# A change to a kernel

A Trainium2 kernel in raw Bass. Each change is traced through the code before it is run; then its result is given, and at the end why.

## The inputs

The reference program's inputs, by name, type and shape:

~~~text
x: float32 [16, 128, 128]
ctx_1024: float32 [16, 128, 128]
fside_BxSx4_0: float32 [16, 128, 4]
mask_Bx1x1xS2_ik0: int32 [16, 1, 1, 128]
g_xattn: float32 [2]
g_ffn: float32 [2]
L0_xattn_Wq: float32 [1024, 128]
L0_xattn_bq: float32 [1024]
L0_xattn_Wk: float32 [1024, 128]
L0_xattn_bk: float32 [1024]
L0_xattn_Wv: float32 [1024, 128]
L0_xattn_bv: float32 [1024]
L0_xattn_Wo: float32 [128, 1024]
L0_xattn_bo: float32 [128]
L0_xattn_Wg: float32 [16, 8]
L0_xattn_bg: float32 [16]
L0_ffn_router_prob: float32 [4, 256, 4]
L0_ffn_norm_w: float32 [128]
L0_ffn_norm_b: float32 [128]
L0_ffn_q_w: float32 [128, 128]
L0_ffn_q_b: float32 [128]
L0_ffn_k_w: float32 [128, 128]
L0_ffn_k_b: float32 [128]
L0_ffn_v_w: float32 [128, 128]
L0_ffn_v_b: float32 [128]
L0_ffn_o_w: float32 [128, 128]
L0_ffn_o_b: float32 [128]
L1_xattn_Wq: float32 [128, 128]
L1_xattn_bq: float32 [128]
L1_xattn_Wk: float32 [128, 128]
L1_xattn_bk: float32 [128]
L1_xattn_Wv: float32 [128, 128]
L1_xattn_bv: float32 [128]
L1_xattn_Wo: float32 [128, 128]
L1_xattn_bo: float32 [128]
L1_xattn_rel_emb: float32 [257, 16]
L1_ffn_router_w: float32 [8, 128]
L1_ffn_router_b: float32 [8]
L1_ffn_W: float32 [8, 128, 256]
L1_ffn_V: float32 [8, 128, 256]
L1_ffn_W_out: float32 [8, 256, 128]
~~~

## The kernel

This version passes the check below. Parts that the changes do not touch are left out, as marked.

~~~python
import math
from contextlib import ExitStack
import numpy as np
import concourse.bass as bass
from concourse import mybir
F32 = mybir.dt.float32
I32 = mybir.dt.int32
U32 = mybir.dt.uint32
ALU = mybir.AluOpType
ACT = mybir.ActivationFunctionType
AX = mybir.AxisListType
B, S, D = 16, 128, 128
NH, DK = 16, 64
PAIRS = NH * DK // 128
NF, NPF = 8, 16
NC = S // NPF
EPS = 1e-5
GMIN = 1e-6
NEG = -1e30
# ... lines 20 to 26 left out
ROW = D + 3
LAST = B - 1
# ... lines 29 to 32 left out
def over_batches(eng, body, tail=1, head=1):
    for b in range(2 * head):
        body(b, b % 2, b, b // 2)
    with eng.Fori(head, B // 2 - tail) as it:
        body(it * 2, 0, None, it)
        body(it * 2 + 1, 1, None, it)
    for b in range(B - 2 * tail, B):
        body(b, b % 2, b, b // 2)
# ... lines 41 to 43 left out
        self.NS = slots
        self.dh = width
        self.nested = nested
# ... lines 47 to 58 left out
        self.s_qke = sem(f"s_qke_{name}")
# ... lines 60 to 62 left out
        self.s_Ve = sem(f"s_Ve_{name}")
# ... lines 64 to 67 left out
        self.s_h = sem(f"s_h_{name}")
        self.s_rs = sem(f"s_rs_{name}")
        self.s_rsr = sem(f"s_rsr_{name}")
        self.s_x = sem(f"s_x_{name}")
        self.s_w = sem(f"s_w_{name}")
        self.s_cst = sem(f"s_cst_{name}")
# ... lines 74 to 95 left out
def build_program(nc, A, out, stop=99):
    ctx = ExitStack()
    with ctx:
# ... lines 99 to 109 left out
        X = sb("X", [128, B, D])
        ident = sb("ident", [128, 128])
        gates = sb("gates", [128, 4])
# ... lines 113 to 130 left out
        Gc = [sb(f"Gc{i}", [128, NC, S]) for i in range(2)]
# ... lines 132 to 135 left out
        bq = sb("bq", [128, PAIRS])
# ... lines 137 to 146 left out
        hS = [sb(f"hS{i}", [128, 128]) for i in range(2)]
# ... lines 148 to 165 left out
        s_qk = sem("s_qk"); s_qke = sem("s_qke"); s_ke = sem("s_ke"); s_G = sem("s_G"); s_Ge = sem("s_Ge")
        s_V = sem("s_V"); s_Ve = sem("s_Ve"); s_st = sem("s_st"); s_mv = sem("s_mv"); s_var = sem("s_var")
        s_rstd = sem("s_rstd"); s_h = sem("s_h"); s_ctx = [sem("s_ctx0"), sem("s_ctx1")]
        s_rs = sem("s_rs")
        s_gd = [sem("s_gd0"), sem("s_gd1")]
        s_x1 = sem("s_x1")
        s_out = sem("s_out")
        NEST, REL = Stage(sem, "nest", 2, 16, True), Stage(sem, "rel", 4, 8, False)
# ... lines 174 to 177 left out
        def unit(i, shape):
            v = Eflat[:, 2048 * i:2048 * i + shape[0] * shape[1]]
            return v.rearrange("p (a m) -> p a m", a=shape[0])
# ... lines 181 to 187 stand in the diff
            st.hm = sb(f"hm_{n}", [128, heads])
        BM = [unit(2 + i, [NH, 128]) for i in range(2)]
        bias1 = unit(4, [NH, 128])
        mneg = unit(5, [B, 128])
        mrow = unit(6, [B, 128])
        valid = sb("valid", [128, B])
# ... lines 194 to 199 left out
        gob = valM[:, 12, :]
        gwide = valM[:, 13, :]
        nwT = sb("nwT", [128, 128]); nbT = sb("nbT", [128, 128])
        nwb = sb("nwb", [128, 2])
        wideT = sb("wideT", [128, 128])
        wide = sb("wide", [128, 128])
        xg = nc.dram_tensor("slot_rows", (SLOTS, ROW), F32).ap()
        blank = sb("blank", [128, ROW])
        Rows = Eflat[:, 6 * 2048:6 * 2048 + B * ROW].rearrange("p (n r) -> p n r", n=B)
# ... lines 209 to 218 left out
        base = tile(1)[:, 32:40]
# ... lines 220 to 229 left out
        token = tile(7)[:, 0:B]
        owner = tile(7)[:, B:2 * B]
        ustrict, ones = valM[:, 14, :], valM[:, 15, :]
# ... lines 233 to 238 left out
        m_w = sem("m_w"); m_st = sem("m_st"); m_mv = sem("m_mv"); m_rstd = sem("m_rstd"); m_h = sem("m_h")
# ... lines 240 to 248 left out
        GD = 16 * 8
        block = ctx.enter_context(nc.Block())
        def vjob(b, i):
            return 2 + i if isinstance(b, int) and b < 0 else b * 5 + (6 + i)
        def xrow(n):
# ... lines 254 to 260 stand in the diff
                pool.wait_ge(s_var, n + 1)
                nc.gpsimd.tensor_tensor(r[:, par:par + 1], r[:, par:par + 1], mhalf[:], ALU.pow).then_inc(s_rstd, 1)
            def residual(n, par):
                pool.wait_ge(st.s_tx, n + 1)
                nc.gpsimd.tensor_tensor(tmpx, tmpx, gob, ALU.add).then_inc(st.s_res, 1)
                pool.wait_ge(st.s_res, n * 2 + 1)
                nc.gpsimd.tensor_tensor(xrow(n), xrow(n), tmpx, ALU.add).then_inc(st.s_res, 1)
            def norm_bias(n, par):
                pool.wait_ge(st.s_Ve, st.job_of_h(n) + 1)
# ... lines 270 to 275 stand in the diff
                                        st.hm[:].unsqueeze(2).to_broadcast([128, heads, 128]), ALU.mult).then_inc(st.s_kz, 1)
            def bias(n, par):
# ... lines 278 to 294 stand in the diff
            else:
                for n in range(3):
                    std(n, n % 2, *std1)
                bias(0, 0)
                keys(0, 0)
            def body(b, par, known, it):
# ... lines 301 to 322 left out
                        route_scatter(pool, m_place)
            if st.nested:
                over_batches(pool, body, 2)
# ... lines 326 to 332 stand in the diff
                nc.scalar.activation(q2[par], bA[:, 0:128], ACT.Identity, bias=st.bq[:], scale=scale)
# ... lines 334 to 341 stand in the diff
                    b = b - 1
                u = b * st.NS + g
                act.wait_ge(st.s_T, u + 1)
                wait(act, st.s_Of, u - 1)
                nc.scalar.copy(PT[g % 2][:].rearrange("p j q -> p (j q)"), bP2[g % 2][:, :]).then_inc(st.s_Te, 1)
            def gated(n, par):
# ... lines 348 to 359 stand in the diff
                    at = st.at(g, par)
                    act.wait_ge(st.s_mx, u + 1)
                    if st.nested:
# ... lines 363 to 373 left out
                    m_score = None if st.nested else route_steps(par, known, it)[1]
                    if m_score is not None and g == 1:
                        route_row(act, m_score)
                    if st.nested and g == 0 and (known is None or known + 3 <= LAST):
# ... lines 378 to 406 stand in the diff
                V_.memset(spare[:, par:par + 1], 0.0)
                V_.bn_aggr(out2[:, par, :], six[:, par, :]).then_inc(s_mv, 1)
            def stats1(n, par):
                stats(n, par, xrow(n), st6, mv, st.s_st, st.s_mv)
            def norm1(n, par, dst, s_done):
                dve.wait_ge(st.s_rstd, n + 1)
                V_.tensor_scalar(dst, xrow(n), mv[:, par, 0:1], rstd[:, par:par + 1], ALU.subtract,
                                 ALU.mult).then_inc(s_done, 1)
            def inner_stats(n, par):
                if not isinstance(n, int) or n >= 2:
                    dve.wait_ge(st.s_tx, n - 1)
                norm1(n, par, h1[par], st.s_h1)
                dve.wait_ge(st.s_h1, n + 1)
                stats(n, par, h1[par], st62, mv2, st.s_st2, st.s_mv2)
            def inner_norm(n, par):
                dve.wait_ge(st.s_rstd2, n + 1)
                if not isinstance(n, int) or n >= 2:
                    dve.wait_ge(st.s_V, st.job_of_h(n - 2) + 1)
                V_.tensor_scalar(hS[par][:], h1[par], mv2[:, par, 0:1], rstd2[:, par:par + 1], ALU.subtract,
                                 ALU.mult).then_inc(st.s_h, 1)
            def evict_h(n, par, job):
                dve.wait_ge(st.s_V, job + 1)
                if not st.nested:
                    V_.tensor_copy(hTs[par][:], bV[:, 0:128]).then_inc(st.s_Ve, 1)
                    return
                V_.tensor_tensor(hTs[par][:], bV[:, 0:128], nwT[:], ALU.mult).then_inc(st.s_Ve, 1)
            def evict_v(par, job):
                dve.wait_ge(st.s_V, job + 1)
                V_.tensor_tensor(V2[par], bV[:, 0:128], st.bv[:], ALU.add).then_inc(st.s_Ve, 1)
            def evict_o(b, g, par):
# ... lines 437 to 441 left out
                dve.wait_ge(st.s_Of, b * NS + (g + 1))
                dve.wait_ge(st.s_rs, b * NS + (g + 1))
                w = 4 * st.dh
                V_.tensor_tensor(O2[:, w * g:w * g + w].rearrange("p (j d) -> p j d", j=4),
                                 bO[:, 0:w].rearrange("p (j d) -> p j d", j=4),
                                 rs[:, at, :].unsqueeze(2).to_broadcast([128, 4, st.dh]), ALU.mult).then_inc(st.s_Oe, 1)
            def evict_ot(n):
                dve.wait_ge(st.s_ot, n + 1)
                V_.tensor_copy(OT2, bY1[:, 0:128]).then_inc(st.s_ote, 1)
            def evict_y(n):
                dve.wait_ge(st.s_y, n + 1)
                if st.nested:
                    if not isinstance(n, int) or n >= 1:
                        dve.wait_ge(st.s_x, n)
                    V_.tensor_tensor(tmpy, bY1[:, 0:128], gwide, ALU.mult).then_inc(st.s_ye, 1)
                    dve.wait_ge(st.s_res, n * 2 + 2)
                    dve.wait_ge(st.s_ye, n + 1)
                    V_.tensor_tensor(xrow(n), xrow(n), tmpy, ALU.add).then_inc(st.s_x, 1)
                else:
# ... lines 461 to 463 left out
                    V_.tensor_tensor(xrow(n), xrow(n), st.bo[:], ALU.add).then_inc(st.s_x, 1)
            def invert(b, g, par):
# ... lines 466 to 470 left out
                dve.wait_ge(st.s_exp, b * NS + (g + 1))
                V_.reciprocal(rs[:, at, :], sums[:, at, :]).then_inc(st.s_rsr, 1)
                dve.wait_ge(st.s_rsr, b * NS + (g + 1))
                if st.nested:
                    reach = wide[:].rearrange("p (h d) -> p h d", d=st.dh)[:, 4 * g:4 * g + 4, 0]
                    V_.tensor_tensor(rs[:, at, :], rs[:, at, :], reach, ALU.mult).then_inc(st.s_rs, 1)
# ... lines 477 to 499 stand in the diff
                src = bS[g % 2][:, :].rearrange("p (j k) -> p j k", j=4)
                if not st.nested:
# ... lines 502 to 504 left out
                    V_.tensor_tensor(P4[g][:], src, BM[par][:, 4 * g:4 * g + 4, :], ALU.add).then_inc(st.s_add, 1)
                    dve.wait_ge(st.s_add, u + 1)
# ... lines 507 to 513 stand in the diff
                if st.nested:
                    if known not in (0, 1):
                        evict_o(b, -3, par)
                    top(b, 1, par)
                    if not first:
                        invert(b, -1, par)
                    if known not in (0, 1):
                        evict_ot(b - 2)
                    if three:
# ... lines 523 to 528 stand in the diff
                        evict_h(b + 2, par, st.job_of_h(b + 2))
                    if one:
                        top(b + 1, 0, 1 - par)
                    invert(b, 0, par)
                    if known not in (0, 1):
                        evict_y(b - 2)
                    if four:
# ... lines 536 to 541 stand in the diff
                    if g == 3 and not first:
                        evict_ot(b - 1)
                    if not (first and g < 3):
                        evict_o(b, g - 3, par)
# ... lines 546 to 565 left out
                    if m_place is not None and g == 0:
                        route_count(dve, m_place)
                    if m_place is not None and g == 1:
                        route_slots(dve, m_place)
                    if g == 3 and not first:
# ... lines 571 to 602 stand in the diff
            def job_h(n, par, job):
                pe.wait_ge(st.s_h, n + 1)
                wait(pe, st.s_Ve, job)
                nc.tensor.transpose(bV[:, 0:128], hS[par][:], ident[:]).then_inc(st.s_V, 1)
            def source(par):
                return hTs[par] if st.nested else ctxS[par]
            def job_v(n, par, job):
                wait(pe, st.s_Ve, job)
                mm(bV[:, 0:128], source(par)[:], st.W[2][:]).then_inc(st.s_V, 1)
            def job_qk(n, par, hjob, half):
                if st.nested:
                    pe.wait_ge(st.s_hb, n + 1)
                else:
                    pe.wait_ge(st.s_Ve, hjob + 1)
                if not st.nested:
                    pe.wait_ge(st.s_ctx[par], (half + 1) * 16)
                wait(pe, st.s_qke, n)
                mm(bA[:, 0:128], st.W[0][:], hTs[par][:])
                mm(bA[:, 128:256], st.W[1][:], source(par)[:]).then_inc(st.s_qk, 1)
            def job_s(b, g, par):
                u = b * NS + g
                if g == 0:
                    pe.wait_ge(st.s_kz, b + 1)
                wait(pe, st.s_exp if st.nested else st.s_add, u - 1)
                mm(bS[g % 2][:, :], q2[par], st.KZ[par][:, 4 * g:4 * g + 4, :].rearrange("p h k -> p (h k)")
                   ).then_inc(st.s_S, 1)
            def job_t(b, g, par):
# ... lines 630 to 639 left out
            def job_pv(b, g, par):
# ... lines 641 to 644 left out
                pe.wait_ge(st.s_Te, b * NS + (g + 1))
                wait(pe, st.s_Oe, b * NS + g)
                if g == 0:
                    pe.wait_ge(st.s_Ve, st.job_of_v(b) + 1)
# ... lines 649 to 652 left out
            def job_ot(n):
                pe.wait_ge(st.s_Oe, n * NS + NS)
                wait(pe, st.s_ye, n)
                nc.tensor.transpose(bY1[:, 0:128], O2, ident[:]).then_inc(st.s_ot, 1)
# ... lines 657 to 671 stand in the diff
                if st.nested:
                    job_s(b, 1, par)
                    if not first:
                        job_t(b, -1, par)
                    if known not in (0, 1):
                        job_ot(b - 2)
                    if not first:
# ... lines 679 to 684 stand in the diff
                    if known not in (0, 1):
                        job_y(b - 2)
                    if not first:
                        job_pv(b, -1, par)
                    if one:
# ... lines 690 to 695 stand in the diff
                    if one or g < 3:
                        job_s(*after(st, b, g, par, it)[:3])
                    if not (first and g == 0):
# ... lines 699 to 715 left out
                    if g == 1 and one:
                        job_v(b + 1, 1 - par, st.job_of_v(b + 1))
                    if g == 2 and two:
# ... lines 719 to 737 stand in the diff
            return due(3, it - 1), due(4, it - 2), due(5, it - 2), due(6, it - 3)
        def rows(m):
            return bass.ds(m * 2, 2)
# ... lines 741 to 745 left out
        def route_norm(dve, m):
            dve.wait_ge(m_rstd, m + 1)
            wait(dve, m_row, m)
            for j in range(2):
                nc.vector.tensor_scalar(hN[:, j, :], xrow(m * 2 + j), mv_r[:, j, 0:1], rstd_r[:, j:j + 1], ALU.subtract,
                                        ALU.mult).then_inc(m_h, 1)
        def route_evict(dve, m):
            dve.wait_ge(m_T, m + 1)
            nc.vector.tensor_copy(hR.rearrange("p n d -> p (n d)"), bA[:, 0:256]).then_inc(m_Te, 1)
        def route_scores(dve, m):
            dve.wait_ge(m_L, m + 1)
            nc.vector.tensor_tensor(scores, bA[:, 0:16].rearrange("p (n e) -> p n e", n=2),
                                    rb.unsqueeze(1).to_broadcast([128, 2, NE]), ALU.add).then_inc(m_Le, 1)
        def route_choose(dve, m):
# ... lines 760 to 776 left out
        def route_count(dve, m):
            V_ = nc.vector
            def then(ins, i):
                ins.then_inc(m_co, 1)
                dve.wait_ge(m_co, m * 6 + (i + 1))
            dve.wait_ge(m_pre, m + 1)
            then(V_.tensor_tensor(pos, bV[:, 0:16].rearrange("p (n e) -> p n e", n=2),
                                  base.unsqueeze(1).to_broadcast([128, 2, NE]), ALU.add), 0)
            V_.tensor_tensor(base, base, bV[:, 16:24], ALU.add).then_inc(m_pos, 1)
        def route_slots(dve, m):
# ... lines 787 to 801 left out
        def route_scatter(pool, m):
# ... lines 803 to 806 left out
            for n in (2 * m, 2 * m + 1):
                for k in range(2):
                    nc.gpsimd.indirect_dma_start(
                        out=xg, out_offset=bass.IndirectOffsetOnAxis(ap=slot_u[:, n, k:k + 1], axis=0),
                        in_=Rows[:, n, :], in_offset=None, bounds_check=SLOTS - 1, oob_is_err=False).then_inc(m_put, 16)
        def route_row(act, m):
            act.wait_ge(m_h, m * 2 + 2)
            nc.scalar.copy(Rows[:, rows(m), 0:D], hN).then_inc(m_row, 1)
        def route_transpose(pe, m, qk):
            pe.wait_ge(m_h, m * 2 + 2)
            pe.wait_ge(REL.s_qke, qk)
            wait(pe, m_Le, m)
            nc.tensor.transpose(bA[:, 0:128], hN[:, 0, :], ident[:])
            nc.tensor.transpose(bA[:, 128:256], hN[:, 1, :], ident[:]).then_inc(m_T, 1)
        def route_logits(pe, m):
            pe.wait_ge(m_Te, m + 1)
            nc.tensor.matmul(bA[:, 0:8], hR[:, 0, :], rwT, start=True, stop=True)
            nc.tensor.matmul(bA[:, 8:16], hR[:, 1, :], rwT, start=True, stop=True).then_inc(m_L, 1)
        def route_prefix(pe, m, jobs):
            pe.wait_ge(m_cnt, m + 1)
            pe.wait_ge(REL.s_Ve, jobs)
# ... lines 828 to 833 left out
            mm(2, ones, 1, start=False).then_inc(m_pre, 1)
        def experts_sp(sp):
            sp.wait_ge(REL.s_x, B)
            sp.dma_start(out.rearrange("b t d -> t b d"), X[:]).then_inc(s_out, 16)
# ... lines 838 to 943 left out
        def _(sp):
# ... lines 945 to 970 left out
            def spread(b1, par, known):
                for hg in range(2):
                    wait(sp, s_Ge, b1 * 4 + (2 * hg + 2))
                    wait(sp, s_P, (b1 - 1) * 4)
                    for h in range(8):
                        sp.dma_start(G[par][:, 8 * hg + h, :],
                                     Gc[hg][NPF * h:NPF * h + NPF, :, :].rearrange("n c m -> n (c m)")).then_inc(s_gd[hg], 16)
            load_ctx(0, 0, 0)
            load_ctx(1, 1, 1)
            def body(b, par, known, it):
# ... lines 981 to 984 left out
            sp.wait_ge(s_x1, B)
            sp.wait_ge(s_G, 4 * B)
            sp.dma_start(bias1, A["rel_bias"]).then_inc(REL.s_w, 16)
            sp.dma_start(mrow.bitcast(I32), A["mask"].partition_broadcast(128)).then_inc(REL.s_w, 16)
            if stop >= 4:
                for dst, name in ((We, "W_e"), (Ve, "V_e"), (Wout, "W_out"), (rwT, "rwT"), (ustrict, "ustrict")):
                    sp.dma_start(dst[:] if dst in (We, Ve, Wout) else dst, A[name]).then_inc(m_w, 16)
                sp.dma_start(token.bitcast(I32), A["token"]).then_inc(m_w, 16)
                sp.dma_start(owner, A["owner"].partition_broadcast(128)).then_inc(m_w, 16)
                sp.dma_start(blank[:].bitcast(I32), A["blank"].partition_broadcast(128)).then_inc(m_w, 16)
                for dst, name in ((rb, "rb"), (iota8, "iota8")):
                    sp.dma_start(dst, A[name].partition_broadcast(128)).then_inc(m_w, 16)
                sp.wait_ge(m_w, 16 * 10)
                sp.dma_start(xg.rearrange("(a p) r -> p a r", p=128),
                             blank[:].unsqueeze(1).to_broadcast([128, SLOTS // 128, ROW])).then_inc(m_fill, 16)
            def rel_ctx(n, par, known):
                if known is None or known >= 2:
                    wait(sp, REL.s_V, REL.job_of_v(n - 2) + 1)
                else:
                    sp.wait_ge(s_x1, B)
                sp.dma_start(ctxS[par][:], A["ctxT"][:, bass.ds(n, 1) if not isinstance(n, int) else slice(n, n + 1), :]
                             .rearrange("d a t -> d (a t)")).then_inc(REL.s_ctx[par], 16)
            if stop >= 3:
                rel_ctx(0, 0, 0)
                rel_ctx(1, 1, 1)
                def body(b, par, known, it):
# ... lines 1011 to 1013 left out
            if stop < 4:
                sp.wait_ge([None, s_x1, NEST.s_x, REL.s_x][stop], B)
                sp.dma_start(out.rearrange("b t d -> t b d"), X[:]).then_inc(s_out, 16)
# ... lines 1017 to 1020 left out
        def _(pool):
# ... lines 1022 to 1061 left out
            def body(b, par, known, it):
                if known is None or known + 3 <= LAST:
                    turns(b + 3, 1 - par)
                if known is None or known + 5 <= LAST:
                    relations(b + 5, 1 - par)
                if known is None or known + 3 <= LAST:
# ... lines 1068 to 1076 stand in the diff
        def _(act):
            act.wait_ge(s_ld, 32)
            nc.scalar.activation(gates[:], graw[:], ACT.Tanh).then_inc(s_xb, 1)
# ... lines 1080 to 1095 left out
            def evict_qk(b1, par, g):
                act.wait_ge(s_qk, b1 * 4 + (g + 1))
                for i in range(2):
                    t = 2 * g + i
                    last = nc.scalar.activation(qS[par][:, t, :], bA[:, 128 * i:128 * i + 128], ACT.Identity,
                                                bias=bq[:, t:t + 1], scale=DK ** -0.5)
                last.then_inc(s_qke, 1)
            def evict_g(b1, g):
                hg, half = g // 2, g % 2
                act.wait_ge(s_G, b1 * 4 + (g + 1))
                if not isinstance(b1, int) or b1 > 0:
                    wait(act, s_gd[hg], b1 * GD)
                nc.scalar.activation(Gc[hg][:, 4 * half:4 * half + 4, :].rearrange("p c m -> p (c m)"), bG[:, :],
                                     ACT.Identity, bias=bgp[:, hg:hg + 1]).then_inc(s_Ge, 1)
# ... lines 1110 to 1113 left out
            def body(b, par, known, it):
                for g in range(4):
# ... lines 1116 to 1128 left out
                        sines(b + 2, par)
                    if known is None or known < LAST:
                        evict_g(b + 1, g)
# ... lines 1132 to 1144 stand in the diff
        def _(dve):
            chain = [0]
            def link(ins):
                chain[0] += 1
                ins.then_inc(s_c, 1)
                dve.wait_ge(s_c, chain[0])
# ... lines 1151 to 1225 left out
            def norm(n, par):
# ... lines 1227 to 1229 left out
                V_.tensor_scalar(hS[par][:], xb, mv[:, par, 0:1], rstd[:, par:par + 1], ALU.subtract,
                                 ALU.mult).then_inc(s_h, 1)
            def evict_h(par, job):
                dve.wait_ge(s_V, job + 1)
                V_.tensor_copy(hTs[par][:], bV[:, 0:128]).then_inc(s_Ve, 1)
            def evict_v(par, g, job):
                dve.wait_ge(s_V, job + 1)
                V_.tensor_tensor(Vs[par][:, 256 * g:256 * g + 256], bV[:, 0:256], bvb[:, 256 * g:256 * g + 256],
                                 ALU.add).then_inc(s_Ve, 1)
            def evict_k(b1, par, g):
                dve.wait_ge(s_qke, b1 * 4 + (g + 1))
# ... lines 1241 to 1245 left out
                last.then_inc(s_ke, 1)
            def evict_o(b, g):
                while g < 0:
                    g += 4
                    b = b - 1
                dve.wait_ge(s_Of, b * 4 + (g + 1))
                dve.wait_ge(s_rs, b * 4 + (g + 1))
                V_.tensor_tensor(Os[:, 4 * g:4 * g + 4, :], bO[:, 0:256].rearrange("p (j d) -> p j d", j=4),
                                 rs[:, g, :].unsqueeze(2).to_broadcast([128, 4, DK]), ALU.mult).then_inc(s_Oe, 1)
            def evict_ot(n, half):
                dve.wait_ge(s_ot, n * 2 + (half + 1))
                V_.tensor_copy(OTs[:, 4 * half:4 * half + 4, :].rearrange("p t q -> p (t q)"), bY1[:, :]).then_inc(s_ote, 1)
            def evict_y(n):
                dve.wait_ge(s_y, n + 1)
                V_.scalar_tensor_tensor(xrow(n), bY1[:, 0:128], gates[:, 0:1], xrow(n), ALU.mult, ALU.add).then_inc(s_ye, 1)
                dve.wait_ge(s_ye, n + 1)
                V_.tensor_tensor(xrow(n), xrow(n), bob[:], ALU.add).then_inc(s_x1, 1)
# ... lines 1263 to 1275 left out
            def top(b, g):
                u = b * 4 + g
                dve.wait_ge(s_S, u + 1)
                wait(dve, s_exp, u - 1)
                V_.tensor_reduce(nmx[:, g % 2, :], bS[g % 2][:, :].rearrange("p (j k) -> p j k", j=4), AX.X,
                                 ALU.max, negate=True).then_inc(s_mx, 1)
            top(0, 0)
            def body(b, par, known, it):
                for g in range(4):
# ... lines 1285 to 1301 left out
                    if g % 2 == 0:
                        dve.wait_ge(s_gd[g // 2], (b + 1) * GD)
# ... lines 1304 to 1318 left out
                    if g == 0 and four:
                        magnitude(b + 4, par)
                    if g == 1 and four:
# ... lines 1322 to 1329 stand in the diff
            evict_y(B - 2)
            evict_o(B, -3)
            evict_o(B, -2)
            evict_o(B, -1)
            evict_ot(LAST, 0)
# ... lines 1335 to 1343 stand in the diff
        def _(pe):
            M = nc.tensor.matmul
            def mm(o, l, r, start=True, stop=True):
                return M(o, l, r, start=start, stop=stop)
            def job_h(n, par, job):
                pe.wait_ge(s_h, n + 1)
                wait(pe, s_Ve, job)
                nc.tensor.transpose(bV[:, 0:128], hS[par][:], ident[:]).then_inc(s_V, 1)
            def job_v(n, par, g, job, half):
                if g == 0:
                    pe.wait_ge(s_ctx[par], (half + 1) * 16)
                wait(pe, s_Ve, job)
                mm(bV[:, 0:256], ctxS[par][:], WvT[:, 256 * g:256 * g + 256]).then_inc(s_V, 1)
            def job_qk(n, par, g, hjob, half):
                if g == 0:
                    pe.wait_ge(s_Ve, hjob + 1)
                    pe.wait_ge(s_ctx[par], (half + 1) * 16)
                wait(pe, s_ke, n * 4 + g)
# ... lines 1362 to 1368 left out
            def job_g(n, par, g):
                if g == 0:
                    pe.wait_ge(s_sin, n + 1)
                wait(pe, s_Ge, n * 4 + g)
# ... lines 1373 to 1375 left out
            def job_t(b, g):
# ... lines 1377 to 1385 left out
            def job_pv(b, g, par):
# ... lines 1387 to 1392 left out
                if g == 0:
                    wait(pe, s_Ve, vjob(b - 1, 3) + 1)
# ... lines 1395 to 1398 left out
            def job_ot(n, half):
# ... lines 1400 to 1409 left out
            def job_y(n):
                pe.wait_ge(s_ote, n * 2 + 2)
                for t in range(PAIRS):
                    last = mm(bY1[:, 0:128], OTs[:, t, :], WoT[:, t, :], start=t == 0, stop=t == PAIRS - 1)
                last.then_inc(s_y, 1)
            def job_s(b, g, par):
                u = b * 4 + g
                pe.wait_ge(s_ke, u + 1)
# ... lines 1418 to 1432 left out
            def body(b, par, known, it):
                first = known == 0
                more = known is None or known < LAST
                for g in range(4):
# ... lines 1437 to 1450 left out
                    if more:
                        job_v(b + 1, 1 - par, g, vjob(b, g), it + par)
                    if not (first and g < 2):
# ... lines 1454 to 1461 stand in the diff
            job_pv(B, -2, 0)
            job_pv(B, -1, 0)
            job_ot(LAST, 0)
# ... lines 1465 to 1473 stand in the diff
         "WoT", "bq", "bk", "bv", "bo", "rel_bias", "mask", "norm_wb", "wide", "wideT"]
NAMES += ["W_e", "V_e", "W_out", "rwT", "ustrict", "rb", "iota8", "token", "owner", "blank"]
NAMES += [f"{x}_{n}" for n in ("nest", "rel") for x in ("Wq", "Wk", "Wv", "Wo", "bq", "bk", "hm", "bv", "bo")]
# ... lines 1477 to 1542 left out
~~~

## The check

Each version is built for the chip and then run in the instruction-level simulator with its race detector on. The run must end, and the outputs must be finite and agree with the reference within bounds. A version can fail by a data race, a semaphore race, a deadlock, NaN or inf, wrong values, a read of memory that it has not written, or a refusal by the build. The simulator fills memory that was never written with NaN and refuses most reads of bytes that still belong to an earlier tile.

## Change 1, to the kernel above

~~~diff
--- before.py
+++ after.py
@@ -181,7 +181,7 @@
         for st in (NEST, REL):
             n = st.name
             heads = 4 * st.NS
-            st.KZ = [unit(i, [heads, 128]) for i in range(2)]
+            st.KZ = ([Gc[i][:] for i in range(2)] if st.nested else [unit(i, [heads, 128]) for i in range(2)])
             st.W = [sb(f"W{x}_{n}", [128, 128]) for x in "qkvo"]
             st.bq, st.bk = sb(f"bq_{n}", [128, 1]), sb(f"bk_{n}", [128, 1])
             st.bv, st.bo = sb(f"bv_{n}", [128, 128]), sb(f"bo_{n}", [128, 128])
@@ -254,7 +254,7 @@
             return X[:, bass.ds(n, 1), :].rearrange("p a d -> p (a d)")
         def after(st, b, g, par, it):
             return (b, g + 1, par, it) if g < st.NS - 1 else (b + 1, 0, 1 - par, it + par)
-        def small_pool(pool, st, before):
+        def small_pool(pool, st):
             def std(n, par, s_mv, s_var, s_rstd, mvt, r):
                 pool.wait_ge(s_mv, n + 1)
                 nc.gpsimd.tensor_tensor(r[:, par:par + 1], mvt[:, par, 1:2], epst[:], ALU.add).then_inc(s_var, 1)
@@ -270,6 +270,8 @@
                 nc.gpsimd.tensor_tensor(hTs[par][:], hTs[par][:], nbT[:], ALU.add).then_inc(st.s_hb, 1)
             def keys(n, par):
                 pool.wait_ge(st.s_qke, n + 1)
+                if st.nested and isinstance(n, int) and n < 2:
+                    pool.wait_ge(s_gd[n], B * GD)
                 wait(pool, st.s_S, (n - 1) * st.NS)
                 heads = 4 * st.NS
                 nc.gpsimd.tensor_tensor(st.KZ[par], k2[par].unsqueeze(1).to_broadcast([128, heads, 128]),
@@ -278,17 +280,19 @@
                 wait(pool, st.s_add, (n - 1) * st.NS)
                 nc.gpsimd.tensor_tensor(BM[par], bias1, mneg[:, bass.ds(n, 1), :].to_broadcast([128, NH, 128]),
                                         ALU.add).then_inc(st.s_bm, 1)
-            pool.wait_ge(before, B)
             pool.wait_ge(st.s_cst, 1)
             std1 = (st.s_mv, st.s_var, st.s_rstd, mv, rstd)
             if st.nested:
                 std2 = (st.s_mv2, st.s_var2, st.s_rstd2, mv2, rstd2)
-                for n in range(3):
-                    std(n, n % 2, *std1)
-                    std(n, n % 2, *std2)
-                    residual(n, n % 2)
-                    if n < 2:
-                        norm_bias(n, n)
+                for n in range(2):
+                    std(n, n, *std1)
+                    std(n, n, *std2)
+                    residual(n, n)
+                std(2, 0, *std1)
+                norm_bias(0, 0)
+                std(2, 0, *std2)
+                norm_bias(1, 1)
+                residual(2, 0)
                 std(3, 1, *std1)
                 std(3, 1, *std2)
                 keys(0, 0)
@@ -326,7 +330,7 @@
             else:
                 for b in range(B):
                     body(b, b % 2, b, b // 2)
-        def small_act(act, st, before):
+        def small_act(act, st):
             def evict_qk(n, par):
                 act.wait_ge(st.s_qk, n + 1)
                 scale = D ** -0.5 if st.nested else st.dh ** -0.5
@@ -334,8 +338,6 @@
                 if not isinstance(n, int) or n >= 2:
                     act.wait_ge(st.s_kz, n - 1)
                 nc.scalar.activation(k2[par], bA[:, 128:256], ACT.Identity, bias=st.bk[:]).then_inc(st.s_qke, 1)
-            act.wait_ge(before, B)
-            act.wait_ge(st.s_cst, 1)
             def evict_t(b, g):
                 while g < 0:
                     g += st.NS
@@ -348,12 +350,16 @@
                 act.wait_ge(st.s_h1, n + 1)
                 wait(act, st.s_res, n * 2)
                 nc.scalar.activation(tmpx, h1[par], ACT.Identity, scale=gates[:, 1:2]).then_inc(st.s_tx, 1)
-            if st.nested:
-                for n in range(3):
-                    gated(n, n % 2)
-            evict_qk(0, 0)
-            if st.nested:
-                evict_qk(1, 1)
+            def start(step):
+                if st.nested and step == 3:
+                    act.wait_ge(st.s_cst, 1)
+                    gated(0, 0)
+                elif st.nested and step == 4:
+                    gated(1, 1)
+                elif st.nested and step == 6:
+                    gated(2, 0)
+                elif st.nested and step == 7:
+                    evict_qk(0, 0)
             def body(b, par, known, it):
                 for g in range(st.NS):
                     u = b * st.NS + g
@@ -378,29 +384,36 @@
                         gated(b + 3, 1 - par)
                     if st.nested and g == 1 and (known is None or known + 2 <= LAST):
                         evict_qk(b + 2, par)
-            over_batches(act, body, 2, 1 if st.nested else 3)
-            evict_t(B, -1)
-        def small_dve(dve, st, before, link):
+            def run(follow=None):
+                if st.nested:
+                    evict_qk(1, 1)
+                else:
+                    act.wait_ge(st.s_cst, 1)
+                    evict_qk(0, 0)
+                over_batches(act, body, 2, 1 if st.nested else 3)
+                evict_t(B, -1)
+            return start, run
+        def small_dve(dve, st, link, follow=None):
             V_ = nc.vector
             NS = st.NS
-            dve.wait_ge(before, B)
-            dve.wait_ge(st.s_w, 16 * (12 if st.nested else 11))
-            link(V_.tensor_scalar(st.bq[:], st.bq[:], D ** -0.5 if st.nested else st.dh ** -0.5, None, ALU.mult))
-            if st.nested:
-                link(V_.tensor_scalar(nwT[:], wideT[:], nwb[:, 0:1], None, ALU.mult))
-                link(V_.tensor_scalar(nbT[:], wideT[:], nwb[:, 1:2], None, ALU.mult))
-                link(V_.tensor_scalar(gwide, wide[:], gates[:, 1:2], None, ALU.mult))
-                V_.tensor_tensor(gob, gwide, st.bo[:], ALU.mult).then_inc(st.s_cst, 1)
-            else:
-                link(V_.tensor_scalar(st.bo[:], st.bo[:], gates[:, 2:3], None, ALU.mult))
-                link(V_.tensor_scalar(mneg, mrow.bitcast(I32), 0, NEG, ALU.is_equal, ALU.mult))
-                link(V_.tensor_reduce(valid[:], mneg, AX.X, ALU.max))
-                V_.tensor_scalar(valid[:], valid[:], 0.5 * NEG, None, ALU.is_gt).then_inc(st.s_cst, 1)
-                if stop >= 4:
-                    dve.wait_ge(m_w, 16 * 10)
-                    V_.tensor_copy(Rows[:, :, D + 2].bitcast(U32), token.bitcast(U32))
-                    V_.memset(base, 0.0)
-                    link(V_.memset(ones, 1.0))
+            def constants():
+                dve.wait_ge(st.s_w, 16 * (12 if st.nested else 11))
+                link(V_.tensor_scalar(st.bq[:], st.bq[:], D ** -0.5 if st.nested else st.dh ** -0.5, None, ALU.mult))
+                if st.nested:
+                    link(V_.tensor_scalar(nwT[:], wideT[:], nwb[:, 0:1], None, ALU.mult))
+                    link(V_.tensor_scalar(nbT[:], wideT[:], nwb[:, 1:2], None, ALU.mult))
+                    link(V_.tensor_scalar(gwide, wide[:], gates[:, 1:2], None, ALU.mult))
+                    V_.tensor_tensor(gob, gwide, st.bo[:], ALU.mult).then_inc(st.s_cst, 1)
+                else:
+                    link(V_.tensor_scalar(st.bo[:], st.bo[:], gates[:, 2:3], None, ALU.mult))
+                    link(V_.tensor_scalar(mneg, mrow.bitcast(I32), 0, NEG, ALU.is_equal, ALU.mult))
+                    link(V_.tensor_reduce(valid[:], mneg, AX.X, ALU.max))
+                    V_.tensor_scalar(valid[:], valid[:], 0.5 * NEG, None, ALU.is_gt).then_inc(st.s_cst, 1)
+                    if stop >= 4:
+                        dve.wait_ge(m_w, 16 * 10)
+                        V_.tensor_copy(Rows[:, :, D + 2].bitcast(U32), token.bitcast(U32))
+                        V_.memset(base, 0.0)
+                        link(V_.memset(ones, 1.0))
             def stats(n, par, src, six, out2, s_st, s_mv):
                 V_.bn_stats(six[:, par, :], src).then_inc(s_st, 1)
                 dve.wait_ge(s_st, n + 1)
@@ -477,23 +490,40 @@
                 else:
                     V_.tensor_tensor(rs[:, at, :], rs[:, at, :], valid[:, bass.ds(b, 1)].to_broadcast([128, 4]),
                                      ALU.mult).then_inc(st.s_rs, 1)
-            if st.nested:
-                for n in range(3):
-                    stats1(n, n % 2)
-                    inner_stats(n, n % 2)
-                    inner_norm(n, n % 2)
-                    if n < 2:
-                        evict_h(n, n, n)
-                stats1(3, 1)
-                inner_stats(3, 1)
-            else:
-                for n in range(3):
-                    stats1(n, n % 2)
-                    if n < 2:
-                        norm1(n, n % 2, hS[n % 2][:], st.s_h)
-                evict_h(0, 0, 0)
-                evict_h(1, 1, 1)
-            evict_v(0, 2)
+            def start(step):
+                if st.nested:
+                    if step == 0:
+                        constants()
+                    elif step == 1:
+                        stats1(0, 0)
+                    elif step == 2:
+                        inner_stats(0, 0)
+                        stats1(1, 1)
+                    elif step == 3:
+                        inner_norm(0, 0)
+                        inner_stats(1, 1)
+                    elif step == 4:
+                        inner_norm(1, 1)
+                        stats1(2, 0)
+                    elif step == 5:
+                        evict_h(0, 0, 0)
+                        inner_stats(2, 0)
+                    elif step == 6:
+                        evict_h(1, 1, 1)
+                        inner_norm(2, 0)
+                        stats1(3, 1)
+                    elif step == 7:
+                        inner_stats(3, 1)
+                elif step == 2:
+                    constants()
+                elif step == 4:
+                    stats1(0, 0)
+                    stats1(1, 1)
+                elif step == 6:
+                    norm1(0, 0, hS[0][:], st.s_h)
+                    norm1(1, 1, hS[1][:], st.s_h)
+                elif step == 7:
+                    stats1(2, 0)
             def top(b, g, par):
                 u = b * NS + g
                 dve.wait_ge(st.s_S, u + 1)
@@ -507,7 +537,6 @@
                     src = P4[g][:]
                 wait(dve, st.s_exp, u - 1)
                 V_.tensor_reduce(nmx[:, g % 2, :], src, AX.X, ALU.max, negate=True).then_inc(st.s_mx, 1)
-            top(0, 0, 0)
             def body(b, par, known, it):
                 first = known == 0
                 one, two, three, four = (known is None or known + n <= LAST for n in (1, 2, 3, 4))
@@ -523,6 +552,8 @@
                         inner_norm(b + 3, 1 - par)
                     if four:
                         stats1(b + 4, par)
+                    if known is not None and known >= B - 4 and follow is not None:
+                        follow(2 * (known - (B - 4)))
                     if not first:
                         evict_o(b, -2, par)
                     if two:
@@ -536,6 +567,8 @@
                         inner_stats(b + 4, par)
                     if one:
                         evict_v(1 - par, st.job_of_v(b + 1))
+                    if known is not None and known >= B - 4 and follow is not None:
+                        follow(2 * (known - (B - 4)) + 1)
                     return
                 m_stats, m_score, m_choose, m_place = route_steps(par, known, it)
                 for g in range(NS):
@@ -571,32 +604,39 @@
                         evict_y(b - 1)
                     if m_score is not None and g == 3:
                         route_scores(dve, m_score)
-            over_batches(dve, body, 2, 1 if st.nested else 3)
-            invert(B, -1, 0)
-            if NS == 4:
-                evict_o(B, -3, 0)
-                if stop >= 4:
-                    route_norm(dve, 6)
-                    route_count(dve, 5)
-                    route_slots(dve, 5)
-                evict_o(B, -2, 0)
-                if stop >= 4:
-                    route_evict(dve, 6)
-                evict_o(B, -1, 0)
-                evict_ot(LAST)
-                if stop >= 4:
-                    route_scores(dve, 6)
-                    route_choose(dve, 6)
-                evict_y(LAST)
-            else:
-                evict_o(B, -3, 0)
-                evict_ot(B - 2)
-                evict_o(B, -2, 0)
-                evict_o(B, -1, 0)
-                evict_y(B - 2)
-                evict_ot(LAST)
-                evict_y(LAST)
-        def small_pe(pe, st, before):
+            def run():
+                if not st.nested:
+                    evict_h(0, 0, 0)
+                    evict_h(1, 1, 1)
+                evict_v(0, 2)
+                top(0, 0, 0)
+                over_batches(dve, body, 2, 1 if st.nested else 3)
+                invert(B, -1, 0)
+                if NS == 4:
+                    evict_o(B, -3, 0)
+                    if stop >= 4:
+                        route_norm(dve, 6)
+                        route_count(dve, 5)
+                        route_slots(dve, 5)
+                    evict_o(B, -2, 0)
+                    if stop >= 4:
+                        route_evict(dve, 6)
+                    evict_o(B, -1, 0)
+                    evict_ot(LAST)
+                    if stop >= 4:
+                        route_scores(dve, 6)
+                        route_choose(dve, 6)
+                    evict_y(LAST)
+                else:
+                    evict_o(B, -3, 0)
+                    evict_ot(B - 2)
+                    evict_o(B, -2, 0)
+                    evict_o(B, -1, 0)
+                    evict_y(B - 2)
+                    evict_ot(LAST)
+                    evict_y(LAST)
+            return start, run
+        def small_pe(pe, st, before, follow=None):
             NS = st.NS
             def mm(o, l, r, start=True, stop=True):
                 return nc.tensor.matmul(o, l, r, start=start, stop=stop)
@@ -657,15 +697,25 @@
             def job_y(n):
                 pe.wait_ge(st.s_ote, n + 1)
                 mm(bY1[:, 0:128], OT2, st.W[3][:]).then_inc(st.s_y, 1)
-            pe.wait_ge(before, B)
-            pe.wait_ge(st.s_cst, 1)
-            job_h(0, 0, 0)
-            job_h(1, 1, 1)
-            job_qk(0, 0, 0, 0)
-            if st.nested:
-                job_qk(1, 1, 1, 0)
-            job_v(0, 0, 2)
-            job_s(0, 0, 0)
+            def start(step):
+                if st.nested:
+                    if step == 4:
+                        pe.wait_ge(s_Ve, vjob(B - 3, 4) + 5)
+                        pe.wait_ge(s_Ge, 4 * B)
+                        job_h(0, 0, 0)
+                    elif step == 5:
+                        job_h(1, 1, 1)
+                    elif step == 6:
+                        pe.wait_ge(s_ke, 4 * B)
+                        job_qk(0, 0, 0, 0)
+                    elif step == 7:
+                        job_v(0, 0, 2)
+                        job_qk(1, 1, 1, 0)
+                elif step == 7:
+                    pe.wait_ge(NEST.s_Ve, 2 * B)
+                    pe.wait_ge(NEST.s_qke, B)
+                    job_h(0, 0, 0)
+                    job_h(1, 1, 1)
             def body(b, par, known, it):
                 first = known == 0
                 one, two = (known is None or known + n <= LAST for n in (1, 2))
@@ -679,6 +729,8 @@
                         job_pv(b, -2, par)
                     if two:
                         job_h(b + 2, par, st.job_of_h(b + 2))
+                    if known is not None and known >= B - 4 and follow is not None:
+                        follow(2 * (known - (B - 4)))
                     if one:
                         job_s(b + 1, 0, 1 - par)
                     job_t(b, 0, par)
@@ -690,6 +742,8 @@
                         job_v(b + 1, 1 - par, st.job_of_v(b + 1))
                     if two:
                         job_qk(b + 2, par, st.job_of_h(b + 2), 0)
+                    if known is not None and known >= B - 4 and follow is not None:
+                        follow(2 * (known - (B - 4)) + 1)
                     return
                 _, m_score, m_choose, m_place = route_steps(par, known, it)
                 for g in range(NS):
@@ -719,19 +773,26 @@
                         job_h(b + 2, par, st.job_of_h(b + 2))
                     if m_choose is not None and g == 3:
                         route_prefix(pe, m_choose, st.job_of_h(b + 2) + 1 if two else 2 * B)
-            over_batches(pe, body, 2, 1 if st.nested else 3)
-            job_t(B, -1, 0)
-            if NS == 2:
-                job_ot(B - 2)
-            job_pv(B, -2, 0)
-            job_pv(B, -1, 0)
-            if NS == 2:
-                job_y(B - 2)
-            if NS == 4 and stop >= 4:
-                route_transpose(pe, 6, B)
-                route_logits(pe, 6)
-            job_ot(LAST)
-            job_y(LAST)
+            def run():
+                if not st.nested:
+                    job_qk(0, 0, 0, 0)
+                    job_v(0, 0, 2)
+                job_s(0, 0, 0)
+                pe.wait_ge(before, B)
+                over_batches(pe, body, 2, 1 if st.nested else 3)
+                job_t(B, -1, 0)
+                if NS == 2:
+                    job_ot(B - 2)
+                job_pv(B, -2, 0)
+                job_pv(B, -1, 0)
+                if NS == 2:
+                    job_y(B - 2)
+                if NS == 4 and stop >= 4:
+                    route_transpose(pe, 6, B)
+                    route_logits(pe, 6)
+                job_ot(LAST)
+                job_y(LAST)
+            return start, run
         def route_steps(par, known, it):
             def due(since, m):
                 return m if stop >= 4 and par == since % 2 and (known is None or known >= since) else None
@@ -1068,9 +1129,9 @@
                     prep(b + 3, 1 - par)
             over_batches(pool, body, 3)
             if stop >= 2:
-                small_pool(pool, NEST, s_x1)
+                small_pool(pool, NEST)
             if stop >= 3:
-                small_pool(pool, REL, NEST.s_x)
+                small_pool(pool, REL)
             if stop >= 4:
                 experts_pool(pool)
         @block.scalar
@@ -1132,13 +1193,16 @@
                         evict_qk(b + 1, 1 - par, g)
                     if g == 3 and (known is None or known + 4 <= LAST):
                         logs(b + 4, par)
+                    if known is not None and known >= B - 2:
+                        start_nest(4 * (known - (B - 2)) + g)
+            start_nest, run_nest = small_act(act, NEST)
             over_batches(act, body, 3)
             act.wait_ge(s_T, 4 * B)
             nc.scalar.copy(PT[1][:].rearrange("p j q -> p (j q)"), bP[:, :]).then_inc(s_Te, 1)
             if stop >= 2:
-                small_act(act, NEST, s_x1)
+                run_nest()
             if stop >= 3:
-                small_act(act, REL, NEST.s_x)
+                small_act(act, REL)[1]()
             if stop >= 4:
                 experts_act(act)
         @block.vector
@@ -1322,8 +1386,12 @@
                         bound(b + 4, par)
                     if g in (2, 3) and three:
                         turns_off(b + 3, 1 - par, g - 2)
+                    if known is not None and known >= B - 2:
+                        start_nest(4 * (known - (B - 2)) + g)
                 if known is None or known + 2 <= LAST:
                     evict_h(par, vjob(b, 4))
+            start_rel, run_rel = small_dve(dve, REL, link)
+            start_nest, run_nest = small_dve(dve, NEST, link, start_rel)
             over_batches(dve, body, 3)
             dve.wait_ge(s_P, 4 * B)
             V_.reciprocal(rs[:, 3, :], sums[:, 3, :]).then_inc(s_rs, 1)
@@ -1335,9 +1403,9 @@
             evict_ot(LAST, 1)
             evict_y(LAST)
             if stop >= 2:
-                small_dve(dve, NEST, s_x1, link)
+                run_nest()
             if stop >= 3:
-                small_dve(dve, REL, NEST.s_x, link)
+                run_rel()
             if stop >= 4:
                 experts_dve(dve, link)
         @block.tensor
@@ -1454,8 +1522,12 @@
                         job_pv(b, g - 2, par)
                     if g == 2 and not first:
                         job_ot(b - 1, 0)
+                    if known is not None and known >= B - 2:
+                        start_nest(4 * (known - (B - 2)) + g)
                 if known is None or known + 2 <= LAST:
                     job_h(b + 2, par, vjob(b, 4))
+            start_rel, run_rel = small_pe(pe, REL, NEST.s_x)
+            start_nest, run_nest = small_pe(pe, NEST, s_x1, start_rel)
             over_batches(pe, body, 3)
             job_t(B, -1)
             job_y(B - 2)
@@ -1465,9 +1537,9 @@
             job_ot(LAST, 1)
             job_y(LAST)
             if stop >= 2:
-                small_pe(pe, NEST, s_x1)
+                run_nest()
             if stop >= 3:
-                small_pe(pe, REL, NEST.s_x)
+                run_rel()
             if stop >= 4:
                 experts_pe(pe)
 NAMES = ["x", "ctxT", "ident", "gates", "box_pn", "box_row", "phase", "wg", "delta", "bg", "WqT", "WkT", "WvT",
~~~

### Trace

1. Hunks in order.
 - `st.KZ` for NEST moves from `unit(0..1)` to `Gc[0..1]`.
 - `small_pool` loses `wait_ge(before, B)`. `keys` gains `wait_ge(s_gd[n], B * GD)` for n < 2. The NEST prologue on the pool is reordered.
 - `small_act` loses `before` and splits into `start(step)` and `run`.
 - `small_dve` splits into `constants`, `start(step)` and `run`. NEST's `body` calls `follow` (REL's `start`) twice per batch from b = 12.
 - `small_pe` gets the same split. The `before` wait moves into `run`, after `job_s(0, 0, 0)`.
 - The main act, vector and tensor bodies call `start_nest(4 * (known - 14) + g)`, which is steps 0..7 in b = 14 and 15.

2. KZ in Gc. `Gc` is [128, NC, S] = [128, 8, 128], and NEST has `heads` = 4·2 = 8, so the shape matches. Are the old bytes still being read? `spread` issues 8 DMAs of 16 per batch and half, 128 = GD, so `s_gd[n]` ends at 16·128 = B·GD. `keys(0)` and `keys(1)` wait for exactly that total, so every read of Gc has landed. Later batches follow in pool order.

3. Static trips. The main `over_batches(..., 3)` unrolls b = 10..15, so `known >= B - 2` sees integers. NEST on the vector engine and PE uses tail 2, so b = 12..15 are static and `follow` gets steps 0..7, each once.

4. NEST prologue, possible cycle between vector, pool, act and PE.
 - Vector step 1 gives `s_mv` 1 and the pool gives `s_rstd` 1. Vector step 2 gives `s_h1` 1, `s_mv2` 1 and `s_mv` 2.
 - Act step 3, `gated(0)`, gives `s_tx` 1, so pool `residual(0)` passes and `std(1)` gives `s_rstd` 2. That frees `inner_stats(1)` in vector step 3.
 - Act step 4, `gated(1)`, needs `s_h1` 2 and `s_res` 2; both exist.
 - PE step 4, `job_h(0)`, needs `s_h` 1 from vector step 3. Vector step 5, `evict_h(0)`, needs `s_V` 1. PE step 5, `job_h(1)`, needs `s_Ve` 1, which vector step 5 supplies.
 - Pool `norm_bias(0)` needs `s_Ve` 1. `std2(2)` needs `s_mv2` 3 from vector step 5. `norm_bias(1)` needs `s_Ve` 2 from vector step 6. In vector step 6 `inner_norm(2)` needs `s_rstd2` 3, and the pool issues that before `norm_bias(1)`.
 - PE step 7 needs `s_qke` 1 from act step 7, which needs `s_qk` 1 from PE step 6.
 The NEST side runs through on the printed lines.

5. Banks shared with the main stage. `pe.wait_ge(s_Ve, vjob(B - 3, 4) + 5)` is 13·5 + 10 + 5 = 80. Jobs are 2 + 4 initially, 5 for each of batches 0..13 (70), and 4 in batch 14: 80. So bV is evicted before NEST's `job_h(0)`. `s_ke` ≥ 64 guards bA, since `evict_k` itself waits for `s_qke`.

6. `hTs` and `hS`. `hTs[1]` is last read by main `job_qk(15, ...)` in PE body 14. NEST's `evict_h(1)` waits for `s_V` 2 from a later PE instruction, and the Trainium skill states that matmuls complete in program order. `hS` was already transposed when the vector engine passed the main `evict_h(15)`. Both hold.

7. Buffers that cannot be placed. `gob` and `gwide` are slices of `valM`, now written at b = 14, and its definition is left out, as are those of `q2`, `k2` and `tmpx`. Nothing is concluded from them.

8. REL prologue on the vector engine. Step 2 runs `constants` in NEST b = 13, waiting for `REL.s_w` 16·11. SP issues the last two of those loads, `bias1` and `mrow`, after `s_x1` ≥ B, already true then. Step 4 does `stats1(0)` and `stats1(1)`, step 6 `norm1(0)` and `norm1(1)` into hS, step 7 `stats1(2)`. Pool must reach REL's `std(0)` for step 6; its NEST work needs `s_qke` 16 and `s_S` up to batch 13, all earlier. No step of REL's vector `start` calls `evict_h`. Those calls stand in `run`: `evict_h(0, 0, 0)` and `evict_h(1, 1, 1)`.

9. REL prologue on PE. Step 7 is the second `follow` in NEST's b = 15: 2·(15 − 12) + 1 = 7. It runs
 `pe.wait_ge(NEST.s_Ve, 2 * B)`, `pe.wait_ge(NEST.s_qke, B)`, `job_h(0, 0, 0)`, `job_h(1, 1, 1)`.
 NEST makes 16 h and 16 v jobs, and v(15) is evicted in vector body 14, so 32 is reached. `job_h(0)` needs `REL.s_h` 1 from vector step 6; it writes bV and raises `REL.s_V` to 1.
 `job_h(1, 1, 1)` contains `wait(pe, st.s_Ve, job)` with job = 1, so it needs `REL.s_Ve` ≥ 1. Who raises that? Only REL's `evict_h(0, 0, 0)`, in `run_rel`.

10. Can the vector engine reach `run_rel` while PE stands there? After its own step 7 it continues NEST's `run`.
 - `invert(B, -1, 0)` needs `s_exp` 32. `job_s(15, 1)` was issued at the top of PE body 15, so this can pass.
 - `evict_o(B, -3, 0)` is batch 14, g = 1. Its `job_pv(15, -1)` precedes PE's step 7, so it can pass.
 - `evict_ot(B - 2)` waits for `s_ot` ≥ 15. `job_ot(14)` is the tail call `job_ot(B - 2)` in PE's `run`, after `over_batches`, hence after step 7.
 The vector engine stops there. PE waits for `REL.s_Ve` 1, which comes later in the vector stream; the vector engine waits for `NEST.s_ot` 15, which comes later in the PE stream. Each stream is in order.

11. Does `wait` perhaps skip the value 1? Its body is left out. Calls such as `wait(pe, st.s_exp if st.nested else st.s_add, u - 1)` fit a helper that drops non-positive counts. For job 1 a real wait is required anyway, because `job_h(1)` overwrites the same `bV[:, 0:128]` that `evict_h(0)` has yet to read; without it the two would race. The old order worked because the vector engine reached `evict_h(0)` without needing anything PE issued after `job_h(1)`.

12. Weighing. Hidden aliases could add a race, but the cycle in steps 9 and 10 depends on no timing: it closes on every schedule when NEST's batch 15 ends. The forecast is a deadlock between the tensor and vector queues.

Verdict before the run: it deadlocks (chance of passing: 4 in 100).

### Result

The version deadlocked.

~~~text
DeadlockException: Deadlock detected!
simulate(): machine quiescent with 14 timeline(s) still parked — deadlock:
  Core 0: DVE waits for PE, PE waits for DVE.
  The program has branches, so an instruction said to be still to come may never run.
  Core 0: DVE is stuck at I-4382 (TensorCopy, kernel.py:463): s_ot_nest (Sem159) is 14 and must be >= 15. PE I-7547 (Matmult, kernel.py:696) would add 1, but comes 7 instructions after I-7538, where PE is stuck; 1 more instruction would add to it.
  Core 0: PE is stuck at I-7538 (Matmult, kernel.py:646): s_Ve_rel (Sem203) is 0 and must be 
~~~

## Trying a fix

Steps 9 and 10 found this fault. DVE I-4382 is `evict_ot(B - 2)`, with `s_ot_nest` at 14 of 15; PE I-7538 is REL's `job_h(1, 1, 1)`, with `s_Ve_rel` at 0, the needed count cut off. The second transpose must follow NEST's PE tail.

~~~diff
--- before.py
+++ after.py
@@ -716,5 +716,4 @@
                     pe.wait_ge(NEST.s_qke, B)
                     job_h(0, 0, 0)
-                    job_h(1, 1, 1)
             def body(b, par, known, it):
                 first = known == 0
@@ -776,4 +775,5 @@
             def run():
                 if not st.nested:
+                    job_h(1, 1, 1)
                     job_qk(0, 0, 0, 0)
                     job_v(0, 0, 2)
~~~

PE can now finish `job_ot(B - 2)` and the rest of NEST, so the vector engine reaches `run_rel` and evicts job 0. That frees `job_h(1, 1, 1)`, whose eviction frees `job_qk` and `job_v`; the job order and counts on `bV` stay 0, 1, 2. The main risk is a race the deadlock hid: REL's early constants and the pool's early `bias(0, 0)` write buffers whose aliases are partly left out. A pass is likely. Chance of passing: 77 in 100.

The patched version passed the check.

The run confirms that the crossed waits are gone and that no second fault shows; the patched version was not run on a chip. The patch cures the fault and gives up the second transpose's place in NEST's batch 15. "must follow NEST's PE tail" is too strong: `evict_h(0, 0, 0)` ahead of `evict_ot(B - 2)` would also break the cycle. Nor does `job_h(1, 1, 1)`'s eviction free `job_qk`, whose `hjob + 1` is 1; only `job_v` needs it.

## Why change 1 failed

The rule comes from the code and the message: each engine's stream runs in order, so two engines stop for good when each waits for an increment that stands later in the other's stream. In the kernel before the change, REL's `job_h` pair came after PE's whole NEST tail, so the vector engine could always reach the eviction between them.

A chip would hang likewise (not run): in-order streams with these waits never advance.

The trace in hindsight. The deciding steps, 9 and 10, hold. Step 6 goes beyond the printed lines: it says `hTs[1]` "is last read by main `job_qk(15, ...)` in PE body 14", but the matmuls of the main `job_qk` and the place where it is called are left out, so that read is inferred. Step 11 rests on the left-out body of `wait`; the message settles that it does block for 1. Step 7's aliases stayed open in the failing version: NEST's constants were written and used before the stop, but the run never ended, so its outputs could not pass the check; the patched version writes the same constants at the same steps and met no fault in the simulator.

To carry over. When a stage's prologue is interleaved into the previous stage's last batches, check for each moved wait that its increment on the other engine stands ahead of anything there that needs, directly or through other engines, a later instruction of the waiting engine; otherwise move the increment forward or the wait back.
